# A change to a kernel

A Trainium2 kernel in raw Bass. Each change is traced through the code before it is run; then its result is given, and at the end why.

## The inputs

From the reference program:

~~~python
kernel_name = 'mk_gnn_ffn_d1_gnn_r32_b0f516'
~~~

The reference program's inputs, by name, type and shape:

~~~text
x: float32 [3125, 256]
src: int32 [53125]
dst: int32 [53125]
L0_gnn_Wq: float32 [256, 256]
L0_gnn_bq: float32 [256]
L0_gnn_Wk: float32 [256, 256]
L0_gnn_bk: float32 [256]
L0_gnn_Wv: float32 [256, 256]
L0_gnn_bv: float32 [256]
L0_gnn_Wskip: float32 [256, 256]
L0_gnn_bskip: float32 [256]
L0_gnn_ln1_g: float32 [256]
L0_gnn_ln1_b: float32 [256]
L0_gnn_W1: float32 [256, 1024]
L0_gnn_b1: float32 [1024]
L0_gnn_W2: float32 [1024, 256]
L0_gnn_b2: float32 [256]
L0_gnn_ln2_g: float32 [256]
L0_gnn_ln2_b: float32 [256]
L0_ffn_Wr: float32 [256, 8]
L0_ffn_br: float32 [8]
L0_ffn_W1: float32 [8, 256, 256]
L0_ffn_b1: float32 [8, 256]
L0_ffn_g1: float32 [8, 256]
L0_ffn_be1: float32 [8, 256]
L0_ffn_m1: float32 [8, 256]
L0_ffn_v1: float32 [8, 256]
L0_ffn_W2: float32 [8, 256, 256]
L0_ffn_b2: float32 [8, 256]
L0_ffn_g2: float32 [8, 256]
L0_ffn_be2: float32 [8, 256]
L0_ffn_m2: float32 [8, 256]
L0_ffn_v2: float32 [8, 256]
L0_ffn_Wo: float32 [8, 256, 256]
L0_ffn_bo: float32 [8, 256]
~~~

## The kernel

This version passes the check below. Parts that the changes do not touch are left out, as marked.

~~~python
from contextlib import ExitStack
import concourse.bass as bass
from concourse import mybir
F32 = mybir.dt.float32
BF16 = mybir.dt.bfloat16
F32R = mybir.dt.float32r
I32 = mybir.dt.int32
ALU = mybir.AluOpType
ACT = mybir.ActivationFunctionType
AX = mybir.AxisListType
P = 128
N, HID, E = 3125, 256, 53125
H, D = 4, 64
FF = 4 * HID
NB, BP = 25, 128
# ... lines 16 to 18 left out
KC = HID // P
LT = 2
TL = LT * P
TILES = (E + TL - 1) // TL
TG, TP = 2, TILES // 2
STEPS = TILES + NB - 1
CP = 8
C = STEPS // CP
SG, SP_ = 2, STEPS // 2
# ... lines 28 to 30 left out
R = H * W
HW_ = D + 1
HALFW = H * HW_
KVW = 2 * HALFW
NEG = -1.0e30
FAR = 8192.0
PV_LAG = CP + 6
SUM_LAG = CP + 8
ADD_LAG = SUM_LAG + 1
LATE = STEPS - SUM_LAG + 1
NQ, NA, NO = 4, 2, 4
FC = FF // P
CW = 4 * BP
CH = [3, 4, 4, 4, 4, 3, 3]
NC = len(CH)
NPT = NC * FC
S_LAG = 2
NE = 8
XP = [(0, 4), (4, 12), (12, 20), (20, NB)]
SGRP = [(0, 4), (4, 8), (8, 12), (12, 16), (16, 20), (20, NB)]
KVB = 4
QEARLY = 9
NP = 2 * NE
NJ = NE * NC
LATE_X = {(0, 0): NC - 2, (0, 1): NC - 2, (3, 0): NC - 1, (3, 1): NC - 1}
LATE_R = {2: NC - 2, 5: NC - 1}
NBA = NB - CH[-1] - CH[-2]
BIAS = NC + 2
LG_AT = [g + 2 * (g >= NC - 2) for g in range(NC)]
LG_DONE = (NC, NC + 4)
LN_EPS = 1e-5
BN_EPS = 1e-3
SCALE = float(D) ** -0.5
def held(eng, turn):
    eng.sem_inc(turn, 1)
def project(nc, ctx, io, keep):
    c = ExitStack()
    with c:
        def sb(name, shape, dt=F32):
            return c.enter_context(nc.sbuf_tensor(name, shape, dt))
        def pb(name, shape):
            return c.enter_context(nc.psum_tensor(name, shape, F32))
        def sem(name):
            return ctx.enter_context(nc.semaphore(name))
        kvst = sb("kvst", [BP, KVB, KVW])
        drelb = sb("drelb", [SP_, SG, TL], BF16)
        xs = sb("xs", [BP, NB, HID])
        wkv = sb("wkv", [P, KC, 2 * HID])
        bkv = sb("bkv", [BP, 2 * HID])
        bqf = sb("bqf", [P, 2 * HID])
        st = sb("st", [BP, NB, 6])
        mv = sb("mv", [BP, NB, 2])
        ve = sb("ve", [BP, NB])
        mh = sb("mh", [BP, NB])
        rs = sb("rs", [BP, NB])
        xn = sb("xn", [BP, 4, HID])
        dint = sb("dint", [TP, TG, TL], I32)
        sint = sb("sint", [TP, TG, TL], I32)
        pint = sb("pint", [TP, TG, 1], I32)
        pf = sb("pf", [TP, TG, 1])
        ne = sb("ne", [TP, TG, TL])
        rec = sb("rec", [TP, TG, 3 * TL])
        io25 = sb("io25", [TP, NB], I32)
        io25f = sb("io25f", [TP, NB])
        before = sb("before", [TP, TG, NB])
        ioS = sb("ioS", [NB, STEPS], I32)
        ioSf = sb("ioSf", [NB, STEPS])
        ioG = sb("ioG", [SP_, SG], I32)
        ioGf = sb("ioGf", [SP_, SG])
        first = sb("first", [NB, 1])
        begun = sb("begun", [NB, STEPS])
        bs = sb("bs", [SP_, SG])
        bm = sb("bm", [SP_, SG])
        tidx = sb("tidx", [SP_, SG], I32)
        grec = sb("grec", [SP_, SG, 3 * TL])
        drel = sb("drel", [SP_, SG, TL])
        mins = sb("mins", [SP_, 3, LT, SG])
        n0row = sb("n0row", [1, LT * STEPS + 1])
        pbrow = sb("pbrow", [1, LT * STEPS])
        v1 = sb("v1", [P, LT * STEPS])
# ... lines 111 to 119 stand in the diff
        s_kvo = keep["s_kvo"] = [sem(f"s_kvo{b}") for b in range(KVB)]
        s_drel = keep["s_drel"] = sem("s_drel")
        s_init, s_iota, s_const, s_pad = sem("s_init"), sem("s_iota"), sem("s_const"), sem("s_pad")
        s_st, s_mv, s_ve, s_rs = sem("s_st"), sem("s_mv"), sem("s_ve"), sem("s_rs")
        s_xn, s_tr, s_xt, s_pr, s_row = sem("s_xn"), sem("s_tr"), sem("s_xt"), sem("s_pr"), sem("s_row")
        s_vf, s_vs = sem("s_vf"), sem("s_vs")
        vf, mhv = keep["vf"], keep["mhv"]
        s_ne, s_made, s_before, s_begun = sem("s_ne"), sem("s_made"), sem("s_before"), sem("s_begun")
        s_tabpe, s_tile, s_rel, s_mins = sem("s_tabpe"), sem("s_tile"), sem("s_rel"), sem("s_mins")
        s_srcI, s_dstR, s_edge = sem("s_srcI"), sem("s_dstR"), sem("s_edge")
        ident, iotaF, iotaP, one = keep["ident"], keep["iotaF"], keep["iotaP"], keep["one"]
        ones = keep["ones"]
        acc, wqs, bqs, onesr = keep["acc"], keep["wqs"], keep["bqs"], keep["onesr"]
        x_v = io["x"][0:FULL * BP].rearrange("(t p) d -> p t d", p=BP)
        x_r = io["x"][FULL * BP:N]
        kv_v = io["kv"].rearrange("(t p) d -> p t d", p=BP)
        rec_v = io["rec"].rearrange("(g p) d -> p g d", p=TP)
        drel_v = io["drel"].rearrange("(g p) d -> p g d", p=SP_)
        dst, src = io["dst"], io["src"]
        WHOLE = TP * TL
        LAST = (TILES - 1) * TL
        def by_step(row):
            return row.rearrange("p (s l) -> p l s", l=LT)
        def as_made(ps, n):
            return ps[0:n, 0:LT * STEPS].rearrange("p (l s) -> p l s", l=LT)
        AT_COUNT, AT_TILES, AT_TABLES, AT_ROWS = 4, 6, 15, 17
        AT_RECORDS, AT_FIRSTS, AT_INDEX, AT_RELATIVE, AT_PLACES, AT_ENDS = 2, 5, 7, 13, 16, 18
        block = c.enter_context(nc.Block())
        @block.sync
        def _(sp):
            def piece(k):
                a, b = XP[k]
                sp.dma_start(xs[:, a:min(b, FULL), :], x_v[:, a:min(b, FULL), :]).then_inc(s_x[k], 16)
                if b > FULL:
                    sp.wait_ge(s_pad, 3)
                    sp.dma_start(xs[0:REST, FULL, :], x_r).then_inc(s_x[k], 16)
# ... lines 156 to 174 stand in the diff
                if t == AT_RECORDS:
                    sp.wait_ge(s_made, 3)
                    sp.dma_start(rec_v, rec[:, :, :]).then_inc(s_rec, 16)
                if t == AT_RELATIVE:
                    sp.wait_ge(s_rel, 3)
                    sp.dma_start(drel_v, drelb[:, :, :]).then_inc(s_drel, 16)
        @block.gpsimd
        def _(pool):
            nc.gpsimd.iota(iop[:, :], pattern=[[0, 1]], base=0, channel_multiplier=1).then_inc(s_iota, 1)
            nc.gpsimd.iota(iof[:, :], pattern=[[1, P]], base=0, channel_multiplier=0).then_inc(s_iota, 1)
            nc.gpsimd.memset(dint[:, 1, :], int(FAR)).then_inc(s_init, 1)
            nc.gpsimd.memset(sint[:, 1, :], 0).then_inc(s_init, 1)
            nc.gpsimd.memset(pint[:, :, :], -1).then_inc(s_init, 1)
            nc.gpsimd.memset(mh[:, :], -0.5).then_inc(s_pad, 1)
            nc.gpsimd.memset(kvst[:, :, :], 0.0).then_inc(s_pad, 1)
            nc.gpsimd.memset(xs[:, FULL, :], 0.0).then_inc(s_pad, 1)
            nc.gpsimd.iota(io25[:, :], pattern=[[BP, NB]], base=0, channel_multiplier=0).then_inc(s_iota, 1)
            nc.gpsimd.iota(ioS[:, :], pattern=[[1, STEPS]], base=0, channel_multiplier=0).then_inc(s_iota, 1)
            nc.gpsimd.iota(ioG[:, :], pattern=[[SP_, SG]], base=0, channel_multiplier=1).then_inc(s_iota, 1)
            nc.gpsimd.memset(bqf[:, :], 0.0).then_inc(s_pad, 1)
            nc.gpsimd.memset(keep["b2f"][:, :], 0.0)
            def roots(k):
                a, b = SGRP[k]
                pool.wait_ge(s_mv, b)
                nc.gpsimd.tensor_scalar(ve[:, a:b], mv[:, a:b, 1], LN_EPS, None, ALU.add).then_inc(s_ve, 1)
                pool.wait_ge(s_ve, k + 1)
                nc.gpsimd.tensor_tensor(rs[:, a:b], ve[:, a:b], mh[:, a:b], ALU.pow).then_inc(s_rs, 1)
            pool.wait_ge(s_pad, 1)
            roots(0)
            nc.gpsimd.memset(acc[:, :, HID:HALFW], 0.0)
            roots(1)
            roots(2)
            roots(3)
            pool.wait_ge(s_tile, 2)
            pool.wait_ge(s_rec, 16)
            for g in range(SG):
                nc.gpsimd.indirect_dma_start(
                    out=grec[:, g, :], out_offset=None, in_=io["rec"],
                    in_offset=bass.IndirectOffsetOnAxis(ap=tidx[:, g:g + 1], axis=0)).then_inc(s_grec, 16)
            roots(4)
            roots(5)
            nc.gpsimd.memset(mhv[:, :, :], -0.5).then_inc(s_vs, 1)
            pool.wait_ge(s_vf, 32)
            nc.gpsimd.tensor_scalar(vf[:, :, :], vf[:, :, :], BN_EPS, None, ALU.add).then_inc(s_vs, 1)
            pool.wait_ge(s_vs, 2)
            nc.gpsimd.tensor_tensor(vf[:, :, :], vf[:, :, :], mhv[:, :, :], ALU.pow)
        @block.scalar
# ... lines 222 to 227 stand in the diff
                act.wait_ge(s_tr, t + 1)
                nc.scalar.activation(acc[:, t, 0:HID], psT[t % 2][:, 0:HID], ACT.Copy).then_inc(s_xt, 1)
            for t in range(NB):
                part(t)
                if t == 3:
                    act.dma_start(wqs[:, :, 0:HID], io["L0_gnn_Wq"].rearrange("(k p) n -> p k n", p=P)).then_inc(s_wqs, 16)
                    act.dma_start(wqs[:, :, HID:2 * HID], io["L0_gnn_Wskip"].rearrange("(k p) n -> p k n", p=P)).then_inc(s_wqs, 16)
                    for k, a in enumerate(("v1", "v2")):
                        act.dma_start(vf[:, k, :], io["L0_ffn_" + a].rearrange("e (a b) -> (e a) b", b=16)).then_inc(s_vf, 16)
                    act.wait_ge(s_pad, 4)
                    for r in (0, 32):
                        act.dma_start(bqf[r:r + 1, 0:HID], io["L0_gnn_bq"].partition_broadcast(1)).then_inc(s_bqs, 16)
                        act.dma_start(bqf[r:r + 1, HID:2 * HID], io["L0_gnn_bskip"].partition_broadcast(1)).then_inc(s_bqs, 16)
# ... lines 241 to 247 stand in the diff
                        act.wait_ge(s_tabpe, 4)
# ... lines 249 to 255 stand in the diff
                pe.wait_ge(s_xn, t + 1)
                if t >= 2:
                    pe.wait_ge(s_xt, t - 1)
                for k in range(KC):
                    last = nc.tensor.transpose(psT[t % 2][:, k * P:(k + 1) * P], xn[:, t % 4, k * P:(k + 1) * P], ident[:, :])
# ... lines 261 to 270 stand in the diff
            rows(0)
            pe.wait_ge(s_wkv, 32)
            for t in range(NB):
                if t + 1 < NB:
                    rows(t + 1)
                products(t)
                if t == AT_COUNT:
                    pe.wait_ge(s_before, 1)
                    for g in range(TG):
                        last = nc.tensor.matmul(psX[0][0:NB, 0:1], before[:, g, :], ones[0:TP, 0:1],
                                                start=(g == 0), stop=(g == TG - 1))
                    last.then_inc(s_tabpe, 1)
                if t == AT_TILES:
                    pe.wait_ge(s_begun, 2)
                    for g in range(SG):
                        nc.tensor.matmul(psX[1][0:SP_, g:g + 1], begun[:, g * SP_:(g + 1) * SP_], ones[0:NB, 0:1],
                                         start=True, stop=True)
                    nc.tensor.matmul(psX[2][0:1, 0:STEPS], ones[0:NB, 0:1], begun[:, :], start=True, stop=True).then_inc(s_tabpe, 1)
                if t == AT_TABLES:
                    pe.wait_ge(s_mins, 3 * LT)
                    for k in range(3):
                        for l in range(LT):
                            for g in range(SG):
                                a = drel[:, g, l * P:(l + 1) * P] if k == 1 else grec[:, g, k * TL + l * P:k * TL + (l + 1) * P]
                                at = l * STEPS + g * SP_
# ... lines 296 to 304 stand in the diff
                                last = nc.tensor.matmul(ps[0:1, at:at + SP_], mins[:, k, l, g:g + 1], ident[0:SP_, 0:SP_],
                                                        start=True, stop=True)
                    last.then_inc(s_tabpe, 1)
        @block.vector
        def _(dve):
            dve.wait_ge(s_iota, 2)
            nc.vector.tensor_copy(iotaP[:, :], iop[:, :]).then_inc(s_const, 1)
            nc.vector.tensor_copy(iotaF[:, :], iof[:, :]).then_inc(s_const, 1)
            nc.vector.memset(ones[:, :], 1.0).then_inc(s_const, 1)
            dve.wait_ge(s_const, 3)
            nc.vector.tensor_scalar(ident[:, :], iotaF[:, :], iotaP[:, 0:1], None, ALU.is_equal).then_inc(s_const, 1)
            def stats(t):
                nc.vector.bn_stats(st[:, t, :], xs[:, t, :]).then_inc(s_st, 1)
            def aggregate(t):
                dve.wait_ge(s_st, t + 1)
                nc.vector.bn_aggr(mv[:, t, :], st[:, t, :]).then_inc(s_mv, 1)
            def arrived(t):
                for k, (a, b) in enumerate(XP):
                    if t == a:
                        dve.wait_ge(s_x[k], 32 if b > FULL else 16)
            def norm(t):
                for k, (a, b) in enumerate(SGRP):
                    if t == a:
                        dve.wait_ge(s_rs, k + 1)
                if t >= 4:
                    dve.wait_ge(s_tr, t - 3)
                nc.vector.tensor_scalar(xn[:, t % 4, :], xs[:, t, :], mv[:, t, 0:1], rs[:, t:t + 1],
                                        ALU.subtract, ALU.mult).then_inc(s_xn, 1)
            def rows(t):
                b = t % KVB
# ... lines 335 to 343 stand in the diff
                nc.vector.tensor_copy(rec[:, :, 0:TL], sint[:, :, :]).then_inc(s_made, 1)
                nc.vector.tensor_copy(rec[:, :, TL:2 * TL], dint[:, :, :]).then_inc(s_made, 1)
                nc.vector.tensor_copy(pf[:, :, :], pint[:, :, :]).then_inc(s_ne, 1)
                dve.wait_ge(s_iota, 5)
                nc.vector.tensor_copy(io25f[:, :], io25[:, :]).then_inc(s_const, 1)
                dve.wait_ge(s_made, 2)
                dve.wait_ge(s_ne, 1)
                nc.vector.tensor_tensor(ne[:, :, 1:TL], rec[:, :, TL + 1:2 * TL], rec[:, :, TL:2 * TL - 1], ALU.not_equal).then_inc(s_ne, 1)
                nc.vector.tensor_tensor(ne[:, :, 0:1], rec[:, :, TL:TL + 1], pf[:, :, :], ALU.not_equal).then_inc(s_ne, 1)
                dve.wait_ge(s_const, 5)
                nc.vector.tensor_tensor(before[:, :, :], io25f[:, :].unsqueeze(1).broadcast_to([TP, TG, NB]),
                                        rec[:, :, 2 * TL - 1:2 * TL].broadcast_to([TP, TG, NB]), ALU.is_gt).then_inc(s_before, 1)
                dve.wait_ge(s_ne, 3)
                nc.vector.tensor_scalar(rec[:, :, 2 * TL:3 * TL], ne[:, :, :], NEG, None, ALU.mult).then_inc(s_made, 1)
                nc.vector.tensor_copy(ioSf[:, :], ioS[:, :]).then_inc(s_const, 1)
                nc.vector.tensor_copy(ioGf[:, :], ioG[:, :]).then_inc(s_const, 1)
            def firsts():
                dve.wait_ge(s_tabpe, 1)
                dve.wait_ge(s_const, 7)
                nc.vector.tensor_tensor(first[:, :], psX[0][0:NB, 0:1], iotaP[0:NB, :], ALU.add).then_inc(s_begun, 1)
                dve.wait_ge(s_begun, 1)
                nc.vector.tensor_scalar(begun[:, :], ioSf[:, :], first[:, 0:1], None, ALU.is_ge).then_inc(s_begun, 1)
            def tiles():
                dve.wait_ge(s_tabpe, 2)
                nc.vector.tensor_scalar(bs[:, :], psX[1][0:SP_, 0:SG], -1.0, None, ALU.add).then_inc(s_tile, 1)
                nc.vector.tensor_scalar(keep["brow"][:, :], psX[2][0:1, 0:STEPS], -1.0, None, ALU.add)
                dve.wait_ge(s_tile, 1)
                nc.vector.tensor_tensor(tidx[:, :], ioGf[:, :], bs[:, :], ALU.subtract).then_inc(s_tile, 1)
                nc.vector.tensor_scalar(bm[:, :], bs[:, :], -float(BP), None, ALU.mult).then_inc(s_tile, 1)
                nc.vector.memset(n0row[:, :], NEG)
                nc.vector.memset(one[:, :], 1.0)
            def query_rows():
                dve.wait_ge(s_wqs, 32)
                for k in range(KC):
                    a = HID + k * P
                    nc.vector.tensor_tensor(wqs[:, k, a:a + P], wqs[:, k, a:a + P], ident[:, :], ALU.add)
                dve.wait_ge(s_bqs, 64)
                nc.vector.tensor_copy(bqs[:, :], bqf[:, :]).then_inc(s_const, 1)
                nc.vector.tensor_copy(onesr[:, :], ones[:, 0:1].broadcast_to([P, P]))
                dve.wait_ge(s_const, 8)
                nc.vector.tensor_tensor(bqs[32:33, :], bqf[32:33, :], bqs[32:33, :], ALU.subtract)
            def relative():
                dve.wait_ge(s_grec, 16 * SG)
                dve.wait_ge(s_tile, 3)
                for g in range(SG):
                    nc.vector.tensor_scalar(drel[:, g, :], grec[:, g, TL:2 * TL], bm[:, g:g + 1], None, ALU.add).then_inc(s_rel, 1)
                for l in range(LT):
                    at = 2 * TL + l * P
                    nc.vector.tensor_reduce(mins[:, 0, l, :], grec[:, :, at:at + P], AX.X, ALU.min).then_inc(s_mins, 1)
                    nc.vector.tensor_reduce(mins[:, 1, l, :], grec[:, :, at + 1:at + P], AX.X, ALU.min).then_inc(s_mins, 1)
                    nc.vector.tensor_copy(mins[:, 2, l, :], grec[:, :, at]).then_inc(s_mins, 1)
                dve.wait_ge(s_rel, 2)
                nc.vector.tensor_copy(drelb[:, :, :], drel[:, :, :]).then_inc(s_rel, 1)
                nc.vector.memset(keep["fwd"][:, :, :, 0:1], NEG).then_inc(s_edge, 1)
                nc.vector.memset(keep["bwd"][:, :, :, 0:1], NEG).then_inc(s_edge, 1)
            def places():
                dve.wait_ge(s_tabpe, 3)
                nc.vector.tensor_copy(by_step(keep["dstR"][:, :]), as_made(psX[1], P)).then_inc(s_dstR, 1)
                nc.vector.tensor_scalar(by_step(v1[:, :]), as_made(psX[1], P), 0.0, NEG, ALU.is_lt, ALU.mult).then_inc(s_dstR, 1)
                nc.vector.tensor_scalar(by_step(v2[:, :]), as_made(psX[1], P), BP - 1.0, NEG, ALU.is_gt, ALU.mult).then_inc(s_dstR, 1)
            def ends():
                dve.wait_ge(s_tabpe, 4)
                dve.wait_ge(s_edge, 2)
                nc.vector.tensor_copy(by_step(n0row[:, 0:LT * STEPS]), as_made(psX[1], 1)).then_inc(s_edge, 1)
                nc.vector.tensor_copy(by_step(pbrow[:, :]), as_made(psX[0], 1)).then_inc(s_edge, 1)
                dve.wait_ge(s_dstR, 3)
                nc.vector.tensor_tensor(keep["valN"][:, :], v1[:, :], v2[:, :], ALU.add)
            nxt = n0row[:, 1:LT * STEPS + 1].rearrange("p (c w) -> p c w", w=W)
            pasts = pbrow[:, :].rearrange("p (c w) -> p c w", w=W)
            def backward(h):
                if h == 0:
                    dve.wait_ge(s_edge, 4)
                    nc.vector.tensor_copy(keep["nxt"][:, :, :], nxt)
                nc.vector.tensor_tensor(keep["bwd"][:, :, h, 1:W + 1], pasts[:, :, ::-1], nxt[:, :, ::-1], ALU.add)
            arrived(0)
            for t in range(4):
# ... lines 420 to 438 stand in the diff
                for p, work in ((AT_RECORDS, records), (AT_FIRSTS, firsts), (AT_INDEX, tiles), (9, query_rows), (AT_RELATIVE, relative),
                                (AT_PLACES, places), (AT_ENDS, ends)):
                    if t == p:
                        work()
                if AT_ENDS < t <= AT_ENDS + H:
                    backward(t - AT_ENDS - 1)
(V_ALPHA, V_F1, V_CARRY, V_INH, V_CIN, V_F2, V_B1, V_BACK, V_IV, V_FD, V_FMIN, V_OH0, V_NEXT, V_BIN, V_G,
 V_DIFF, V_FAC) = range(1, 18)
NV = 17
(T_IN, T_TAIL, T_CARRY, T_HEAD, T_IV, T_OUT, T_FAC) = range(1, 8)
NT = 7
def attend(nc, ctx, io, keep):
    c = ExitStack()
    with c:
        def sb(name, shape, dt=F32):
            return c.enter_context(nc.sbuf_tensor(name, shape, dt))
        def pb(name, shape):
            return c.enter_context(nc.psum_tensor(name, shape, F32))
        def sem(name):
            return ctx.enter_context(nc.semaphore(name))
        ident, iotaF, iotaP, one = keep["ident"], keep["iotaF"], keep["iotaP"], keep["one"]
        q3, acc, brow = keep["q3"], keep["acc"], keep["brow"]
        wqs, bqs, onesr = keep["wqs"], keep["bqs"], keep["onesr"]
        s_kvo, s_drel = keep["s_kvo"], keep["s_drel"]
        dstR, valN = keep["dstR"], keep["valN"]
        ring = sb("ring", [P, W, CR + 1, HALFW])
        idx = sb("idx", [P, 2, W], I32)
        stc = sb("stc", [P, 2, H, W])
        ohT = [sb(f"ohT{b}", [BP, W * P], BF16) for b in range(2)]
        noh = sb("noh", [BP, CR])
        oh = sb("oh", [P, NO, LT, BP])
        oh0 = sb("oh0", [1, BP])
        prod = sb("prod", [P, 2, LT * HID])
        alpha = sb("alpha", [P, 2, H, W])
        alm = sb("alm", [P, H, W])
        dif = sb("dif", [P, H, W])
        nrow = sb("nrow", [R, P])
        F1 = sb("F1", [R, P])
        F2 = sb("F2", [R, P])
        B1 = sb("B1", [R, P])
        Gm = sb("Gm", [R, P])
        cin = sb("cin", [R, 1])
        bin_ = sb("bin_", [R, 1])
        carry = sb("carry", [1, H, W + 1])
        back = sb("back", [1, H, W + 1])
        iv = sb("iv", [1, H, W])
        inh = sb("inh", [1, H, W])
        fd = sb("fd", [1, H])
        fm = sb("fm", [1, H])
        fx = sb("fx", [1, H])
        fac = sb("fac", [BP, H])
        qst = sb("qst", [BP, 2, 2 * HID])
        psQ = [pb(f"psQ{b}", [P, 512]) for b in range(NQ)]
        psA = [pb(f"psA{b}", [P, 512]) for b in range(NA)]
        psM = pb("psM", [P, 512])
        psR = pb("psR", [P, 512])
        tails = psR[0:1, 0:H * (W + 1)].rearrange("p (h w) -> p h w", h=H)
        heads = psR[0:1, 256:256 + H * (W + 1)].rearrange("p (h w) -> p h w", h=H)
        GM = 264
        s_set = sem("s_set")
        s_idx, s_stc = sem("s_idx"), sem("s_stc")
        s_kv = [sem(f"s_kv{k}") for k in range(CP)]
        s_bc = [sem(f"s_bc{b}") for b in range(2)]
        s_oht, s_noh = sem("s_oht"), sem("s_noh")
        s_qe, s_prod, s_alpha = sem("s_qe"), sem("s_prod"), sem("s_alpha")
        s_mv, s_mp = sem("s_maxv"), sem("s_maxp")
        s_nrow, s_exp, s_fx, s_resc = sem("s_nrow"), sem("s_exp"), sem("s_fx"), sem("s_rescaled")
        s_pvd = sem("s_pv_dve")
        s_pv, s_oh, s_ohp, s_agg, s_acc = sem("s_pv"), sem("s_oh"), sem("s_oh_pool"), sem("s_agg"), sem("s_acc")
        s_qp, s_qhi, s_qr1, s_qmid, s_qlo = sem("s_qp"), sem("s_qhi"), sem("s_qr1"), sem("s_qmid"), sem("s_qlo")
        s_qres, s_zero = sem("s_qres"), sem("s_zero")
        s_reso = [sem(f"s_reso{b}") for b in range(2)]
        s_w1, s_row, s_hvd, s_res = sem("t_w1"), sem("t_row"), sem("t_hvd"), sem("t_res")
        keep.update(s_w1=s_w1, s_row=s_row, s_hvd=s_hvd, s_res=s_res)
        res_v = io["res"].rearrange("(t p) d -> p t d", p=BP)
        drel_row = io["drel"].rearrange("s l -> (s l)")
        block = c.enter_context(nc.Block())
        def walk(at):
            for place in range(STEPS + ADD_LAG):
                at(place // RING, place % RING, place < RING)
        def live(i, j, fresh, lag=0):
            return 0 <= RING * i + j - lag < STEPS
        def staged(i, j, fresh):
            return live(i, j - j % CP, fresh, CP)
        def onehot(b, k):
            if b < STEPS - NO:
                return oh[:, b % RING % NO, k, :]
            n = b - (STEPS - NO)
            return prod[:, n // 2, (n % 2) * LT * BP + k * BP:(n % 2) * LT * BP + (k + 1) * BP]
        def shared(i, j):
            return RING * i + j >= STEPS
        @block.sync
        def _(sp):
# ... lines 532 to 555 left out
            for n, a in (("g1b", "ln1_g"), ("be1", "ln1_b")):
                sp.dma_start(keep[n][:, :], io["L0_gnn_" + a].partition_broadcast(BP)).then_inc(s_row, 16)
            sp.dma_start(keep["b2f"][0:2, :], io["L0_gnn_b2"].partition_broadcast(2)).then_inc(s_row, 16)
            sp.dma_start(keep["b1r"][:, :], io["L0_gnn_b1"].rearrange("(c p) -> c p", p=P)).then_inc(s_row, 16)
            sp.dma_start(io["roots"].rearrange("l (q b) -> q l b", b=16), keep["vf"][:, :, :]).then_inc(s_hvd, 16)
            for cc in range(CR, C):
# ... lines 562 to 565 left out
        def _(pool):
# ... lines 567 to 587 left out
            for b in range(LATE, STEPS):
                if b < STEPS - NO:
                    pool.wait_ge(s_agg, b - NO + 1)
                else:
                    pool.wait_ge(s_alpha, STEPS)
# ... lines 593 to 597 left out
        def _(act):
            def project_out(t):
# ... lines 600 to 603 left out
                nc.scalar.activation(qst[:, t % 2, :], psA[t % NA][:, :], ACT.Copy).then_inc(s_qres, 1)
                act.wait_ge(s_qres, t + 1)
                nc.scalar.activation(q3[:, 0, t, :], qst[:, t % 2, 0:HID], ACT.Copy).then_inc(s_qhi, 1)
                nc.scalar.activation(acc[:, t, 0:HID].rearrange("p (k n) -> p k n", k=KC),
                                     iotaF[:, :].unsqueeze(1).broadcast_to([P, KC, P]), ACT.Copy, scale=0.0).then_inc(s_zero, 1)
                act.wait_ge(s_qr1, t + 1)
                nc.scalar.activation(q3[:, 1, t, :], qst[:, t % 2, 0:HID], ACT.Copy).then_inc(s_qmid, 1)
            def places(cc, par, fresh):
                if not fresh:
                    act.wait_ge(s_kv[CP - 1], 16 * LT * (cc - 1))
                nc.scalar.activation(idx[:, par, :], keep["srcI"][:, bass.ds(W * cc, W)], ACT.Copy).then_inc(s_idx, 1)
            def starts(m, par):
                nc.scalar.activation(stc[:, par, :, :], keep["startN"][:, bass.ds(W * m, W)].unsqueeze(1).broadcast_to([P, H, W]),
                                     ACT.Copy).then_inc(s_stc, 1)
# ... lines 618 to 620 left out
            def at(i, j, fresh):
# ... lines 622 to 627 left out
                if staged(i, j, fresh):
                    if jj == 0:
                        starts(m, (j // CP - 1) % 2)
                        act.wait_ge(s_mp, NT * m + T_IN)
                        nc.scalar.activation(nrow[:, 0:P], psM[0:R, P:2 * P], ACT.Copy).then_inc(s_nrow, 1)
# ... lines 633 to 638 left out
                if live(i, j, fresh, PV_LAG):
# ... lines 640 to 642 left out
                    for k in range(LT if shared(i, j) is False else 1):
                        for h in range(H):
                            row = ring[:, LT * (sj % CP) + k, sj // CP, h * HW_:(h + 1) * HW_]
                            last = nc.scalar.activation(row[:, 0:D], row[:, 0:D], ACT.Copy, scale=row[:, D:HW_])
# ... lines 647 to 649 left out
        def _(pe):
# ... lines 651 to 666 left out
            def rest(i, j, fresh):
# ... lines 668 to 670 left out
                if live(i, j, fresh, SUM_LAG):
# ... lines 672 to 674 left out
                    if b >= STEPS - PV_LAG:
                        pe.wait_ge(s_pvd, b - (STEPS - PV_LAG) + 1)
# ... lines 677 to 684 left out
                    for k in range(LT):
                        last = nc.tensor.matmul(psA[sj % NA][0:BP, 0:HALFW], onehot(b, k),
# ... lines 687 to 697 left out
                if jj == 2:
                    pe.wait_ge(s_mv, NV * m + V_INH)
                    nc.tensor.matmul(psR[0:R, 128:129], inh[:, :, :].rearrange("p h w -> p (h w)"), one[0:1, 0:1],
# ... lines 701 to 704 left out
                if jj == 4:
                    pe.wait_ge(s_mv, NV * m + V_FD)
                    nc.tensor.matmul(psR[0:R, 384:385], iv[:, :, :].rearrange("p h w -> p (h w)"), one[0:1, 0:1],
# ... lines 708 to 715 left out
            def project(t):
                if t >= NA:
                    pe.wait_ge(s_qres, t - NA + 1)
                for k in range(KC):
                    nc.tensor.matmul(psA[t % NA][:, :], acc[:, t, k * P:(k + 1) * P], wqs[:, k, :], start=(k == 0), stop=False)
# ... lines 721 to 734 left out
        def _(dve):
# ... lines 736 to 825 left out
            def at(i, j, fresh):
# ... lines 827 to 861 left out
                if live(i, j, fresh, ADD_LAG):
# ... lines 863 to 868 left out
                    row = acc[:, bass.ds(blk, 1), :].rearrange("p a d -> p (a d)")
                    nc.vector.tensor_tensor(row, row, psA[sj % NA][0:BP, 0:HALFW], ALU.add).then_inc(s_acc, 1)
# ... lines 871 to 881 left out
                if (j - ADD_LAG + 1) % CP == 0 and live(i, j, fresh, ADD_LAG - 1):
# ... lines 883 to 890 left out
                    row = acc[:, bass.ds(blk, 1), :].rearrange("p a (h e) -> p (a h) e", h=H)
                    nc.vector.tensor_tensor(row, row, fac[:, :].unsqueeze(2).broadcast_to([BP, H, HW_]), ALU.mult).then_inc(s_resc, 1)
            walk(at)
def tail(nc, ctx, io, keep):
    c = ExitStack()
    with c:
        def sb(name, shape, dt=F32):
            return c.enter_context(nc.sbuf_tensor(name, shape, dt))
        def pb(name, shape):
            return c.enter_context(nc.psum_tensor(name, shape, F32))
        def sem(name):
            return ctx.enter_context(nc.semaphore(name))
        ident, iotaF, iotaP, acc, scT = keep["ident"], keep["iotaF"], keep["iotaP"], keep["acc"], keep["scT"]
# ... lines 904 to 950 left out
        psF = [pb(f"psF{b}", [P, 512]) for b in range(4)]
        psT = pb("psT2", [P, 512])
        psO = [pb(f"psO{b}", [P, 512]) for b in range(3)]
        s_w1, s_row, s_hvd, s_res = keep["s_w1"], keep["s_row"], keep["s_hvd"], keep["s_res"]
# ... lines 955 to 1021 left out
        def _(sp):
# ... lines 1023 to 1064 left out
            for g in range(NC):
                sp.wait_ge(s_ob, o_at["L3", NJ - NC + g, len(banks(g)) - 1] + 1)
                full = size(g) - (1 if g == NC - 1 else 0)
                sp.dma_start(out_f[:, first(g):first(g) + full, :], acc[:, first(g):first(g) + full, 0:HID]).then_inc(s_out, 16)
                if g == NC - 1:
                    sp.dma_start(out_r, acc[0:REST, NB - 1, 0:HID]).then_inc(s_out, 16)
# ... lines 1071 to 1140 left out
        def _(act):
            def columns(kind, g, k):
# ... lines 1143 to 1146 left out
                nc.scalar.activation(tf[:, n % 2, 0:cols(g)], psT[:, 0:cols(g)], ACT.Copy)
                high = hTh[:, g % 2, k, 0:cols(g)] if kind == "T" else xh[:, k, tokens(g)]
                nc.scalar.activation(high, psT[:, 0:cols(g)], ACT.Copy).then_inc(s_th, 1)
            def plain(g):
# ... lines 1151 to 1153 left out
                for u in range(size(g)):
                    last = nc.scalar.activation(xn2[:, u, :], acc[:, first(g) + u, 0:HID], ACT.Identity, bias=nm[:, u:u + 1],
# ... lines 1156 to 1163 left out
            def gelu(p):
# ... lines 1165 to 1169 left out
                ps = psF[p % 4][:, 0:cols(g)]
                nc.scalar.activation(gf[:, p % 4, 0:cols(g)], ps, ACT.Gelu, bias=b1c[:, m:m + 1])
                nc.scalar.activation(gTh[:, p % 4, 0:cols(g)], ps, ACT.Gelu, bias=b1c[:, m:m + 1]).then_inc(s_ev, 1)
            def hidden(layer, i):
                e, g = i // NC, i % NC
                for m in range(KC):
# ... lines 1176 to 1178 left out
                    ps = psF[n % 4][:, 0:cols(g)]
                    col = KC * e + m
                    bias, scale = scT[:, 2 * layer - 1, col:col + 1], scT[:, 2 * layer - 2, col:col + 1]
                    nc.scalar.activation(gf[:, n % 4, 0:cols(g)], ps, ACT.Relu, bias=bias, scale=scale).then_inc(s_ev, 1)
            def weight_high(e, l):
                n = 4 + 3 * e + l
                act.wait_ge(s_we[n % 4], 16 * (n // 4 + 1))
                nc.scalar.activation(half(e, l, 0), we[:, n % 4, :].rearrange("p (k n) -> p k n", k=KC), ACT.Copy).then_inc(s_wh, 1)
# ... lines 1187 to 1189 left out
            def w1_high(q):
                nc.scalar.activation(w1h[:, q // 2, (q % 2) * CW:(q % 2 + 1) * CW], gf[:, q, :], ACT.Copy).then_inc(s_wh, 1)
# ... lines 1192 to 1196 left out
            for q in range(4):
                act.wait_ge(s_we[q], 16)
                nc.scalar.activation(w2h[:, 2 * q:2 * q + 2, :], we[:, q, :].rearrange("p (m n) -> p m n", m=2), ACT.Copy).then_inc(s_wh, 1)
# ... lines 1200 to 1233 left out
        def _(pe):
# ... lines 1235 to 1251 left out
            def columns(kind, g, k):
                bank_free((kind, g, k))
                pe.wait_ge(s_h if kind == "T" else s_xn, g + 1)
                src = acc[:, blocks(g), :] if kind == "T" else xn2
                for u in range(size(g)):
                    last = nc.tensor.transpose(psT[:, u * BP:(u + 1) * BP], src[:, u, k * P:(k + 1) * P], ident[0:BP, 0:BP])
# ... lines 1258 to 1277 left out
            def hidden_first(p):
                g, m = p // FC, p % FC
                ps = product_free(p)
# ... lines 1281 to 1286 left out
                for k in range(KC):
                    nc.tensor.matmul(ps[:, 0:cols(g)], w1l[:, k, at], x0[:, k, :], start=(k == 0), stop=False)
                    nc.tensor.matmul(ps[:, 0:cols(g)], w1h[:, k, at], x1[:, k, :], start=False, stop=False)
                for k in range(KC):
                    last = nc.tensor.matmul(ps[:, 0:cols(g)], w1h[:, k, at], x0[:, k, :], start=False, stop=(k == KC - 1))
                last.then_inc(s_ff, 1)
            def hidden_second(p):
# ... lines 1294 to 1299 left out
                for b, pair in enumerate(banks(g)):
                    ps = psO[o_at["S", g, b] % 3]
                    if m == 0:
                        output_free(("S", g, b))
                        nc.tensor.matmul(ps[:, 0:len(pair) * HID], ones2[:, :], b2s[:, 0:len(pair), :].rearrange("q u d -> q (u d)"),
                                         start=True, stop=False)
                    for u in pair:
                        out = ps[:, (u % 2) * HID:(u % 2 + 1) * HID]
# ... lines 1308 to 1312 left out
            def layer(l, i):
# ... lines 1314 to 1324 left out
                for m in range(KC):
                    ps = product_free(f_at[f"L{l}", i, m])[:, 0:cols(g)]
                    at = slice(m * P, (m + 1) * P)
                    for k in range(KC):
                        nc.tensor.matmul(ps, lo[:, k, at], x0[:, k, :], start=(k == 0), stop=False)
                        nc.tensor.matmul(ps, hi[:, k, at], x1[:, k, :], start=False, stop=False)
                    for k in range(KC):
                        last = nc.tensor.matmul(ps, hi[:, k, at], x0[:, k, :], start=False, stop=(k == KC - 1))
                    last.then_inc(s_ff, 1)
            def third(i):
# ... lines 1335 to 1339 left out
                for b, pair in enumerate(banks(g)):
                    ps = output_free(("L3", i, b))
                    for u in pair:
                        out = ps[:, (u % 2) * HID:(u % 2 + 1) * HID]
# ... lines 1344 to 1350 left out
            def biases(g):
                pe.wait_ge(s_pd, td_at["wT", g] + 1)
                for b, pair in enumerate(banks(g)):
                    ps = output_free(("bias", g, b))
                    for u in pair:
                        out = ps[:, (u % 2) * HID:(u % 2 + 1) * HID]
# ... lines 1357 to 1369 left out
            pe.wait_ge(s_row, 64)
# ... lines 1371 to 1411 left out
        def _(dve):
            def rows(t, n):
                return t[:, :].unsqueeze(1).broadcast_to([BP, n, HID])
            def x1(t):
                return acc[:, t, 0:HID]
            def values(g):
# ... lines 1418 to 1420 left out
                nc.vector.tensor_tensor(
                    y[:, 0:n, :].rearrange("p t (h d) -> p (t h) d", h=H),
                    acc[:, blocks(g), :].rearrange("p t (h e) -> p (t h) e", h=H)[:, :, 0:D],
# ... lines 1424 to 1438 left out
                if g == 0:
                    dve.wait_ge(s_row, 64)
# ... lines 1441 to 1564 left out
            def denominators(a, b, done):
                ends = acc[:, a:b, :].rearrange("p t (h e) -> p t h e", h=H)[:, :, :, D]
# ... lines 1567 to 1660 left out
def build(nc, io):
    io = dict(io)
    io["kv"] = nc.dram_tensor("kv_rows", [NPAD, KVW], F32, kind="Internal").ap()
    io["roots"] = nc.dram_tensor("variance_roots", [2, NE * HID], F32, kind="Internal").ap()
    io["res"] = nc.dram_tensor("residual", [NPAD, HID], F32, kind="Internal").ap()
    io["rec"] = nc.dram_tensor("tile_records", [TILES, 3 * TL], F32, kind="Internal").ap()
    io["drel"] = nc.dram_tensor("step_destinations", [STEPS, TL], BF16, kind="Internal").ap()
    with ExitStack() as ctx:
        keep = {}
        def sb(stack, name, shape, dt=F32):
            keep[name] = stack.enter_context(nc.sbuf_tensor("k_" + name, shape, dt))
# ... lines 1672 to 1674 left out
        sb(ctx, "one", [1, 1])
# ... lines 1676 to 1684 left out
        with ExitStack() as summed:
            sb(summed, "acc", [BP, NB, HALFW])
            with ExitStack() as graph:
# ... lines 1688 to 1691 left out
                sb(graph, "brow", [1, STEPS], I32)
                sb(graph, "srcI", [P, LT * STEPS], I32)
                for n in ("dstR", "startN", "valN"):
                    sb(graph, n, [P, LT * STEPS])
                for n in ("fwd", "bwd"):
                    sb(graph, n, [1, C, H, W + 1], BF16)
                sb(graph, "nxt", [1, C, W], BF16)
# ... lines 1699 to 1701 left out
_INS = ["x", "src", "dst"] + ["L0_gnn_" + n for n in (
    "Wq", "bq", "Wk", "bk", "Wv", "bv", "Wskip", "bskip", "ln1_g", "ln1_b", "W1", "b1", "W2", "b2", "ln2_g", "ln2_b")] + [
    "L0_ffn_" + n for n in ("Wr", "br", "W1", "b1", "g1", "be1", "m1", "v1", "W2", "b2", "g2", "be2", "m2", "v2", "Wo", "bo")]
def kernel(**inputs):
# ... lines 1706 to 1711 left out
    for name in _INS:
        a = _np.ascontiguousarray(inputs[name])
        arrays[f"in_{name}"] = a
        io[name] = nc.dram_tensor(f"in_{name}", a.shape, _mybir.dt.from_np(a.dtype), kind="ExternalInput").ap()
    io["out"] = nc.dram_tensor("out_0", (N, HID), _mybir.dt.float32, kind="ExternalOutput").ap()
# ... lines 1717 to 1719 left out
~~~

## The check

Each version is built for the chip and then run in the instruction-level simulator with its race detector on. The run must end, and the outputs must be finite and agree with the reference within bounds. A version can fail by a data race, a semaphore race, a deadlock, NaN or inf, wrong values, a read of memory that it has not written, or a refusal by the build. The simulator fills memory that was never written with NaN and refuses most reads of bytes that still belong to an earlier tile.

## Change 1, to the kernel above

~~~diff
--- before.py
+++ after.py
@@ -111,9 +111,9 @@
         v2 = sb("v2", [P, LT * STEPS])
         iop = sb("iop", [P, 1], I32)
         iof = sb("iof", [P, P], I32)
-        psKV = [pb(f"psKV{b}", [P, 512]) for b in range(2)]
+        psKV = [pb(f"psKV{b}", [P, 512]) for b in range(3)]
         psT = [pb(f"psT{b}", [P, 512]) for b in range(2)]
-        psX = [pb(f"psX{b}", [P, 512]) for b in range(4)]
+        psX = [pb(f"psX{b}", [P, 512]) for b in range(3)]
         s_x = [sem(f"s_x{k}") for k in range(len(XP))]
         s_wkv, s_bkv, s_wqs, s_bqs = sem("s_wkv"), sem("s_bkv"), sem("s_wqs"), sem("s_bqs")
         s_ed, s_rec, s_grec = sem("s_ed"), sem("s_rec"), sem("s_grec")
@@ -156,19 +156,7 @@
             def store(t):
                 sp.wait_ge(s_row, t + 1)
                 sp.dma_start(kv_v[:, t, :], kvst[:, t % KVB, :]).then_inc(s_kvo[t % KVB], 16)
-            piece(0)
-            piece(1)
-            sp.wait_ge(s_init, 3)
-            for t, a in ((dint, dst), (sint, src)):
-                sp.dma_start(t[:, 0, :], a[0:WHOLE].rearrange("(p l) -> p l", l=TL)).then_inc(s_ed, 16)
-                sp.dma_start(t[0:TP - 1, 1, :], a[WHOLE:LAST].rearrange("(p l) -> p l", l=TL)).then_inc(s_ed, 16)
-                sp.dma_start(t[TP - 1:TP, 1, 0:E - LAST], a[LAST:E].rearrange("(p l) -> p l", p=1)).then_inc(s_ed, 16)
-            lasts = dst[0:LAST].rearrange("(t l) -> t l", l=TL)[:, TL - 1:TL]
-            with nc.allow_non_contiguous_dma(reason="one word per edge tile"):
-                sp.dma_start(pint[1:TP, 0, :], lasts[0:TP - 1, :]).then_inc(s_ed, 16)
-                for g in range(1, TG):
-                    sp.dma_start(pint[0:TP, g, :], lasts[g * TP - 1:(g + 1) * TP - 1, :]).then_inc(s_ed, 16)
-            for k in range(2, len(XP)):
+            for k in range(len(XP)):
                 piece(k)
             for t in range(NB):
                 store(t)
@@ -222,6 +210,16 @@
         def _(act):
             act.dma_start(wkv[:, :, 0:HID], io["L0_gnn_Wk"].rearrange("(k p) n -> p k n", p=P)).then_inc(s_wkv, 16)
             act.dma_start(wkv[:, :, HID:2 * HID], io["L0_gnn_Wv"].rearrange("(k p) n -> p k n", p=P)).then_inc(s_wkv, 16)
+            act.wait_ge(s_init, 3)
+            for t, a in ((dint, dst), (sint, src)):
+                act.dma_start(t[:, 0, :], a[0:WHOLE].rearrange("(p l) -> p l", l=TL)).then_inc(s_ed, 16)
+                act.dma_start(t[0:TP - 1, 1, :], a[WHOLE:LAST].rearrange("(p l) -> p l", l=TL)).then_inc(s_ed, 16)
+                act.dma_start(t[TP - 1:TP, 1, 0:E - LAST], a[LAST:E].rearrange("(p l) -> p l", p=1)).then_inc(s_ed, 16)
+            lasts = dst[0:LAST].rearrange("(t l) -> t l", l=TL)[:, TL - 1:TL]
+            with nc.allow_non_contiguous_dma(reason="one word per edge tile"):
+                act.dma_start(pint[1:TP, 0, :], lasts[0:TP - 1, :]).then_inc(s_ed, 16)
+                for g in range(1, TG):
+                    act.dma_start(pint[0:TP, g, :], lasts[g * TP - 1:(g + 1) * TP - 1, :]).then_inc(s_ed, 16)
             act.dma_start(bkv[:, 0:HID], io["L0_gnn_bk"].partition_broadcast(BP)).then_inc(s_bkv, 16)
             act.dma_start(bkv[:, HID:2 * HID], io["L0_gnn_bv"].partition_broadcast(BP)).then_inc(s_bkv, 16)
             def part(t):
@@ -241,7 +239,7 @@
                 if t == AT_PLACES:
                     act.wait_ge(s_tabpe, 3)
                     nc.scalar.activation(by_step(keep["srcI"][:, :]), as_made(psX[0], P), ACT.Copy).then_inc(s_srcI, 1)
-                    nc.scalar.activation(by_step(keep["startN"][:, :]), as_made(psX[2], P), ACT.Copy)
+                    nc.scalar.activation(by_step(keep["startN"][:, :]), as_made(psX[2], P), ACT.Copy).then_inc(s_srcI, 1)
                 if AT_ENDS < t <= AT_ENDS + H:
                     h = t - AT_ENDS - 1
                     if h == 0:
@@ -249,7 +247,7 @@
                         act.wait_ge(s_edge, 1)
                     for l in range(LT):
                         nc.scalar.activation(keep["fwd"][:, :, h, 1 + l:W + 1:LT],
-                                             psX[3][0:1, l * STEPS:(l + 1) * STEPS].rearrange("p (c j) -> p c j", c=C), ACT.Copy)
+                                             psX[2][0:1, l * STEPS:(l + 1) * STEPS].rearrange("p (c j) -> p c j", c=C), ACT.Copy)
         @block.tensor
         def _(pe):
             def rows(t):
@@ -261,10 +259,10 @@
                 last.then_inc(s_tr, 1)
             def products(t):
                 pe.wait_ge(s_xt, t + 1)
-                if t >= 2:
-                    pe.wait_ge(s_row, t - 1)
+                if t >= 3:
+                    pe.wait_ge(s_row, t - 2)
                 for k in range(KC):
-                    last = nc.tensor.matmul(psKV[t % 2][:, :], acc[:, t, k * P:(k + 1) * P], wkv[:, k, :],
+                    last = nc.tensor.matmul(psKV[t % 3][:, :], acc[:, t, k * P:(k + 1) * P], wkv[:, k, :],
                                             start=(k == 0), stop=(k == KC - 1))
                 last.then_inc(s_pr, 1)
             pe.wait_ge(s_const, 4)
@@ -296,9 +294,9 @@
                                 last = nc.tensor.transpose(psX[k][:, at:at + SP_], a, ident[0:SP_, 0:SP_])
                     last.then_inc(s_tabpe, 1)
                 if t == AT_ROWS:
-                    pe.wait_ge(s_srcI, 1)
+                    pe.wait_ge(s_srcI, 2)
                     pe.wait_ge(s_dstR, 3)
-                    for k, ps in ((0, psX[3]), (1, psX[0]), (2, psX[1])):
+                    for k, ps in ((0, psX[2]), (1, psX[0]), (2, psX[1])):
                         for l in range(LT):
                             for g in range(SG):
                                 at = l * STEPS + g * SP_
@@ -335,9 +333,9 @@
                 dve.wait_ge(s_pr, t + 1)
                 if t >= KVB:
                     dve.wait_ge(s_kvo[b], 16 * (t // KVB))
-                nc.vector.tensor_tensor(kvst[:, b, HALFW:HALFW + HID], psKV[t % 2][:, 0:HID], bkv[:, 0:HID], ALU.add)
+                nc.vector.tensor_tensor(kvst[:, b, HALFW:HALFW + HID], psKV[t % 3][:, 0:HID], bkv[:, 0:HID], ALU.add)
                 nc.vector.tensor_tensor(kvst[:, b, 0:HALFW].rearrange("p (h e) -> p h e", h=H)[:, :, 0:D],
-                                        psKV[t % 2][:, HID:2 * HID].rearrange("p (h d) -> p h d", h=H),
+                                        psKV[t % 3][:, HID:2 * HID].rearrange("p (h d) -> p h d", h=H),
                                         bkv[:, HID:2 * HID].rearrange("p (h d) -> p h d", h=H), ALU.add).then_inc(s_row, 1)
             def records():
                 dve.wait_ge(s_ed, 128)
@@ -420,19 +418,19 @@
                 stats(t)
             for t in range(4):
                 aggregate(t)
-            norm(0)
-            norm(1)
+            for t in range(3):
+                norm(t)
             dve.wait_ge(s_bkv, 32)
             dve.wait_ge(s_pad, 2)
             for t in range(NB):
-                early = [4, 5, 6, 7] if t == 0 else [t + 7] if t + 7 < NB else []
-                if t + 2 < 4:
-                    norm(t + 2)
+                early = [4, 5, 6, 7, 8] if t == 0 else [t + 8] if t + 8 < NB else []
+                if t + 3 < 4:
+                    norm(t + 3)
                 for n in early:
                     arrived(n)
                     stats(n)
-                if 4 <= t + 2 < NB:
-                    norm(t + 2)
+                if 4 <= t + 3 < NB:
+                    norm(t + 3)
                 for n in early:
                     aggregate(n)
                 rows(t)
~~~

### Trace

1. The hunks in order.
 - PSUM: `psKV` goes from 2 to 3 buffers and `psX` from 4 to 3.
 - Sync: the s_init wait and eight edge loads (s_ed) go, and the pieces run as one loop.
 - Scalar: the same loads appear after the wkv loads.
 - Scalar: the `startN` copy gains an increment of s_srcI.
 - Scalar: `fwd` reads psX[2] instead of psX[3].
 - Tensor: `products` uses psKV[t % 3], with a guard on s_row at t - 2.
 - Tensor: AT_ROWS waits for s_srcI 2 and puts k=0 in psX[2].
 - Vector: `rows` reads psKV[t % 3].
 - Vector: the norms run three ahead and the statistics eight ahead.

2. Space. Each [P, 512] F32 tensor is 2048 bytes a partition, one bank. Before: 2+2+4 = 8. After: 3+2+3 = 8. The Trainium skill's PSUM page gives 8 banks, so it fits exactly. No SBUF tensor changes.

3. Numbers. TILES = (53125+255)//256 = 208, TP = 104, STEPS = 208+24 = 232, SP_ = 116, LT*STEPS = 464 columns, inside one bank. LAST = 207*256 = 52992 and E-LAST = 133.

4. Moved loads. Do all the increments still arrive? Three loads for each of dint and sint give 96, and the two pint loads give 32, so 128, which is what `dve.wait_ge(s_ed, 128)` asks. Can a load meet its memset? The three s_init increments are the memsets of dint[:,1,:], sint[:,1,:] and pint, and `act.wait_ge(s_init, 3)` stands before the first load. The tail dint[103, 1, 133:] and pint[0,0] keep the memset's bytes. Vector reads them after s_ed, which comes only from DMAs issued after that wait, so the order is transitive. Copies without transpose, cast or accumulate are legal on the scalar queue by the Trainium skill's DMA page. The loads write disjoint places, so no completion order among them is needed. The whole total is awaited, so no partial count can mislead. Closed.

5. Did Sync lose an ordering it needed? `piece(3)` has its own `sp.wait_ge(s_pad, 3)`, and the stores wait on s_row. The rec and drel stores wait on s_made and s_rel. None relies on s_init. Scalar now waits for Pool's first memsets, and Pool has no wait before them, so this cannot cycle.

6. psKV rotation. Matmuls 0, 1 and 2 take banks 0, 1, 2, each fresh. Matmul 3 takes bank 0 after s_row 1, the increment on the second read in `rows(0)`. Matmul 12 takes bank 0 after s_row 10, from rows(9). Matmul 24 takes bank 0 after s_row 22, from rows(21). The first read in each `rows` precedes the signalled one on Vector's strict FIFO queue. Reads use the same t % 3 after `dve.wait_ge(s_pr, t + 1)`. No two engines are let onto one bank together.

7. psX[2] over its life. At t=6 the tensor engine writes row 0, 232 columns; `tiles` reads it into brow without an increment. At t=15 the transposes overwrite it after s_mins 6. Those increments come from `relative`, later on the same Vector queue and after a further wait on s_tile, so the brow read is complete. At t=16 Scalar reads it into startN. At t=17 the row products overwrite row 0. Can that meet the startN copy? s_srcI becomes 1 at the psX[0] copy and 2 at the startN copy, both on Scalar. `pe.wait_ge(s_srcI, 2)` therefore covers both reads. This is the new reuse that the smaller psX brings, and the new increment covers it.

8. Other banks in AT_ROWS. k=1 goes to psX[0], whose reader srcI is covered by the same wait. k=2 goes to psX[1], whose three readers in `places` are covered by `pe.wait_ge(s_dstR, 3)`. Afterwards `ends` reads psX[1] as n0row and psX[0] as pbrow, as before, and `fwd` reads psX[2] after `act.wait_ge(s_tabpe, 4)`, which is k=0's bank. Vector and Scalar are then on different banks. Each product is single with start=True, so stale bits do not enter. No printed use of psX[3] remains.

9. Does the wait for 2 cycle? Scalar reaches its t=16 work after part(16), needing s_tr 17 and s_tabpe 3. The tensor engine gives s_tabpe 3 at t=15, and rows(16) ran at the top of that iteration. Its stop at t=17 comes after products(17), which needs s_xt 18, so Scalar has by then passed t=16. Vector's `places` at t=16 needs s_pr 17 and s_tabpe 3, both earlier. Closed.

10. Vector coverage. norm(0), norm(1), norm(2) come first; t=0 runs norm(3), t=1 norm(4), t=12 norm(15), t=21 norm(24); t=22 to 24 run none. Statistics: t=0 covers 4 to 8, t=1 covers 9, t=12 covers 20, t=16 covers 24. `arrived` fires at n=4, 12 and 20, at t=0, 4 and 12, and every piece is issued before the stores. No tile is skipped or repeated, and the in-order counts s_st, s_mv and s_xn stay aligned.

11. xn has four slots. norm(4) at t=1 waits for s_tr 1, so slot 0 was transposed. norm(15) waits for s_tr 12, tile 11. norm(24) waits for s_tr 21, tile 20, slot 0. Can this wait lock? Iteration t needs s_tr t, the transposes of tile t-1. Those need s_xn t, already given, and s_xt t-2. The tensor engine reaches them at its iteration t-2, behind products(t-3), which wants s_row t-5. Vector has by then finished rows(t-1).

12. Do the roots arrive before the earlier norms? norm(4) at t=1 needs s_mv 8; t=0 leaves 9. norm(8) at t=5 needs 12; t=4 leaves 13. norm(12) at t=9 needs 16; t=8 leaves 17. norm(16) at t=13 needs 20; t=12 leaves 21. norm(20) at t=17 needs 25; t=16 leaves exactly 25. One tile less of lookahead would have stopped here; the change to t + 8 keeps it.

13. Pool sits between roots(3) and roots(4) on s_tile 2 and s_rec 16. s_tile 2 comes from `tiles` at t=7 and s_rec from the store after s_made 3 at t=2, both before Vector stops at norm(16) in t=13. `tiles` needs s_tabpe 2 from the tensor engine at t=6, which needs s_begun 2 from Vector at t=5, which needs s_tabpe 1 from t=4, which needs s_before from t=2. rows(5) on the tensor engine at t=4 needs norm(5), done at Vector's t=2; rows(7) needs norm(7), from t=4. At t=15 it wants s_mins 6 from Vector's t=13, whose own needs include s_pr 14 and s_grec. No cycle.

14. Weighing. The riskiest new access is the row product into psX[2] over the startN source, covered by the second s_srcI increment with `pe.wait_ge(s_srcI, 2)`. The tightest count is s_mv 25 before norm(20), met at t=16. The arithmetic is unchanged, so values should match. The forecast is a pass.

Verdict before the run: it passes the check (chance of passing: 95 in 100).

### Result

The version passed the check. It also gave the right result on a Trainium2 chip.

## Why change 1 passed

A near version deadlocked:

~~~text
DeadlockException: Deadlock detected!
simulate(): machine quiescent with 21 timeline(s) still parked — deadlock:
  core 0 I-158: parked on SemWait { wait: SyncWait { sync_type: semaphore, id: 121, ant_name: Some("s_mv"), wait_mode: sem_ge_imm, wait_value: Some(25), wait_reg: None }, receive_overhead_ns: 35 }
  core 0 I-238: parked on SemWait { wait: SyncWait { sync_type: semaphore, id: 125, ant_name: Some("s_tr"), wait_mode: sem_ge_imm, wait_value: Some(21), wait_reg: None }, receive_overhead_ns: 8 }
[cut]
~~~

From that version to this one:

~~~diff
--- before.py
+++ after.py
@@ -424,5 +424,5 @@
             dve.wait_ge(s_pad, 2)
             for t in range(NB):
-                early = [4, 5, 6, 7] if t == 0 else [t + 7] if t + 7 < NB else []
+                early = [4, 5, 6, 7, 8] if t == 0 else [t + 8] if t + 8 < NB else []
                 if t + 3 < 4:
                     norm(t + 3)
~~~

`SGRP` makes the last group (20, 25). On Vector, `norm(20)` first waits for `s_rs` 6. That comes from `roots(5)`, where Pool waits for `s_mv` 25, so all 25 tiles must be aggregated before `norm(20)`.

With the norms three ahead, `norm(20)` runs at t = 17, before that trip's `aggregate`.

In the near version `[t + 7]` means t = 16 aggregates tile 23, so `s_mv` stands at 24. Tile 24 would be aggregated at t = 17, behind `norm(20)` on the same queue. Pool waits for Vector and Vector for Pool. The message shows the first half: a wait on `s_mv` for 25. The parked `s_tr` wait for 21 is likely Scalar's `part(20)`, which needs the transposes of tile 20 and so `norm(20)`.

Here `[t + 8]` lets t = 16 aggregate tile 24, giving exactly 25. The earlier groups had a spare tile: `norm(16)` at t = 13 needs 20, and the near version had 20 even so. The last group holds five tiles, not four, which is why it alone failed.

The old loop ran norms two ahead: `norm(20)` at t = 18, after t = 17 had aggregated tile 24. The rule and the count of 24 come from the code; the message confirms that a wait for `s_mv` 25 was never met.

The trace in hindsight. The forecast was right. Step 12 decided it: it counted `s_mv` before each group's first norm, found 25 against 25 for `norm(20)`, and said that one tile less of lookahead "would have stopped here". The near version's run confirms that. 

Recounted: `norm(4)` needs 8 and has 9, `norm(8)` 12 and 13, `norm(12)` 16 and 17, `norm(16)` 20 and 21, `norm(20)` 25 and 25. The pass in the simulator also bears out step 13, which found no cycle through Pool's index wait, and the right result on the chip agrees.

To carry over. When a software-pipelined loop runs a consumer further ahead, count for every group, the uneven last one above all, whether the producer steps queued earlier on that engine already supply the semaphore value that the other engine waits for.
